# A change to a kernel

A Trainium2 kernel in raw Bass. Each change is traced through the code before it is run; then its result is given, and at the end why.

## The inputs

The reference program's inputs, by name, type and shape:

~~~text
x: float32 [12500, 256]
src: int32 [212500]
dst: int32 [212500]
edge_attr_64: float32 [212500, 64]
L0_gnn_W_message: float32 [320, 256]
L0_gnn_mlp_W0: float32 [256, 256]
L0_gnn_mlp_b0: float32 [256]
L0_gnn_mlp_W1: float32 [256, 256]
L0_gnn_mlp_b1: float32 [256]
L0_gnn_mlp_W2: float32 [256, 256]
L0_gnn_mlp_b2: float32 [256]
L0_gnn_ln_aggr_scale: float32 [256]
L0_gnn_ln_aggr_bias: float32 [256]
L0_gnn_ln_out_scale: float32 [256]
L0_gnn_ln_out_bias: float32 [256]
~~~

## The kernel

This version passes the check below. Parts that the changes do not touch are left out, as marked.

~~~python
import numpy as np
import concourse.bass as bass
from concourse import mybir
from contextlib import ExitStack
F32 = mybir.dt.float32
BF16 = mybir.dt.bfloat16
I32 = mybir.dt.int32
ALU = mybir.AluOpType
ACT = mybir.ActivationFunctionType
AX = mybir.AxisListType
P = 128
D = 256
DE = 64
F = D + DE
GT = 1664
G = 8
RG = 8
OG = 4
# ... lines 19 to 24 stand in the diff
EPS = 1e-6
def sizes(n_nodes, n_edges):
    nb = -(-n_nodes // P)
    per_load = max(k for k in range(1, 8) if nb % k == 0)
    return nb, (per_load, -(-n_edges // P)), -(-n_edges // (P * GT)) * GT
def build(nc, x, src, dst, edges, w_message, w_mlp, feature_params, row_params, out, NB, XB, T):
    NG = T // G
    RT = RG * G
    ROUNDS = NG // RG
# ... lines 34 to 47 stand in the diff
    h_table = nc.dram_tensor("h_table", (NB * P, D), F32, kind="Internal").ap()
    dump = nc.dram_tensor("dump", (P, D), F32, kind="Internal").ap()
    x_blocks = x.rearrange("(b p) d -> p b d", p=P)
    h_blocks = h_table.rearrange("(b p) d -> p b d", p=P)
    x_rows = x.rearrange("(p b) d -> p b d", p=P)
    h_rows = h_table.rearrange("(p b) d -> p b d", p=P)
    out_blocks = out.rearrange("(b p) d -> p b d", p=P)
    ctx = ExitStack()
    with ctx:
# ... lines 57 to 60 left out
        def sem(name):
            return ctx.enter_context(nc.semaphore(name))
        steer = sb("steer", [1, NG, W], I32)
        ring = sb("ring", [P, RT, F])
        ring_flat = ring[:, :, :].rearrange("p t f -> p (t f)")
        E_, D_, C_, B_, A_ = range(LAG)
        def in_ring(first, n):
            return [ring[:, first + k, 0:D] for k in range(n)]
# ... lines 69 to 71 left out
        w_end, scaled_end, o_end = in_ring(20, LAG), in_ring(25, LAG), in_ring(30, LAG)
        ST_end = ring_flat[:, 36 * F:36 * F + 3 * P].rearrange("p (c n) -> p c n", n=P)
        few = ring_flat[:, 40 * F:40 * F + 140].rearrange("p (j k) -> p j k", k=20)
        stats_end, mv_end = few[:, :, 0:6], few[:, :, 6:8]
        var_end, std_end, ry_end, rt_end, ru_end, rstd_end = (few[:, :, 8 + k] for k in range(6))
        onehot = sb("onehot", [P, OG * G, P])
        close_hot = sb("close_hot", [P, P])
        src_all = sb("src_all", [P, NG, G], I32)
        dst_f = sb("dst_f", [P, T])
        dst_rel = sb("dst_rel", [P, T + AHEAD * G])
# ... lines 82 to 88 stand in the diff
        last_i = flat[:, T:2 * T].bitcast(I32)
        below = dst_rel[:, 0:T]
        visit_rows = sb("visit_rows", [P, 7, D])
        rel = visit_rows[:, :, :].rearrange("p j f -> p (j f)")[:, 0:T]
        zero_w = sb("zero_w", [P, P], BF16)
        zero_row = sb("zero_row", [P, F], BF16)
        iota_i = sb("iota_i", [P, P], I32)
        iota = sb("iota", [P, P])
        lane_i = sb("lane_i", [P, 1], I32)
        lane = sb("lane", [P, 1])
        block_start_i = sb("block_start_i", [P, NB], I32)
        block_start = sb("block_start", [P, NB])
        parity_i = sb("parity_i", [1, NB], I32)
# ... lines 102 to 104 left out
        visit_sel = sb("visit_sel", [1, NB], I32)
        whole_f = sb("whole_f", [1, 4])
        whole = sb("whole", [1, 4], I32)
        spans = sb("spans", [P, NG])
        widest = sb("widest", [P, 1])
        highest = sb("highest", [P, 1])
        wrong = sb("wrong", [P, 2])
# ... lines 112 to 115 left out
        ok_i = sb("ok_i", [P, 1], I32)
        opened_ok = sb("opened_ok", [1, NG])
        blk_sum = sb("blk_sum", [1, NG])
        at_f = sb("at_f", [1, NG])
        at_g = sb("at_g", [1, NG])
# ... lines 121 to 130 left out
        wm = sb("wm", [P, 3, D])
        wl = sb("wl", [P, 3, 2, D])
        fp = sb("fp", [P, 4, 2])
        rows = sb("rows", [P, 3 * D])
        b2_row = rows[:, 2 * D:3 * D]
        S_cur = sb("S_cur", [P, F])
        ST = sb("ST", [P, 3, P])
        h_in = sb("h_in", [P, D])
# ... lines 139 to 142 left out
        z = sb("z", [P, D])
# ... lines 144 to 149 left out
        o = sb("o", [P, D])
# ... lines 151 to 162 left out
        agg = agg_bank[:, 0:D]
        back = agg_bank[:, D:2 * D]
        zT = z_bank[:, 0:D]
        n_wrong_at = y_bank[:, D:D + 2]
        y = [z_bank[:, D:2 * D], y_bank[:, 0:D]]
        r = [r_bank[:, k * D:(k + 1) * D] for k in range(2)]
        agg_end = {B_: r_bank[:, 0:D], A_: acc_banks[:, 0, 0:D]}
        zT_end = {B_: acc_banks[:, 1, 0:D], A_: st_bank[:, 0:D]}
        y0_end = {B_: acc_banks[:, 1, D:2 * D], A_: st_bank[:, D:2 * D]}
        y1_end = {C_: y_bank[:, 0:D], B_: z_bank[:, D:2 * D], A_: acc_banks[:, 0, 0:D]}
# ... lines 173 to 180 stand in the diff
        raw_src_in = sem("raw_src_in")
        params_in = sem("params_in")
        iotas = sem("iotas")
        setup_step = sem("setup_step")
        lasts_ready = sem("lasts_ready")
        blocks_ready = sem("blocks_ready")
        dst_ready = sem("dst_ready")
        rel_ready = sem("rel_ready")
        wrong_ready = sem("wrong_ready")
        wrong_counted = sem("wrong_counted")
        x_stats_ready = sem("x_stats_ready")
        x_moments_ready = sem("x_moments_ready")
        x_std_ready = sem("x_std_ready")
        x_step = sem("x_step")
        x_norm_ready = sem("x_norm_ready")
        h_ready = sem("h_ready")
        w2_ready = sem("w2_ready")
# ... lines 198 to 209 stand in the diff
        h_in_in = sem("h_in_in")
        late_in = sem("late_in")
        block_closed = sem("block_closed")
        block_saved = sem("block_saved")
        st_done = sem("st_done")
        ST_ready = sem("ST_ready")
        agg_ready = sem("agg_ready")
        back_ready = sem("back_ready")
        moments_ready = sem("moments_ready")
# ... lines 219 to 230 left out
        end_rows_in = sem("end_rows_in")
# ... lines 232 to 249 left out
        engines = ExitStack()
        block = engines.enter_context(nc.Block())
        steer_flat = steer[:, :, :].rearrange("a g n -> a (g n)")
        def registers(eng, n):
            return [eng.alloc_register(f"number{i}_of_{n}") for i in range(n)]
        def numbers(eng, regs, table, start, *tops):
            eng.load(regs, table[0:1, bass.ds(start, len(regs))])
            return [eng.snap(r, min_val=0, max_val=tops[min(k, len(tops) - 1)]) for k, r in enumerate(regs)]
        def floored(eng, to, n):
            eng.reg_alu(to, n, 0, ALU.max)
            return eng.snap(to, min_val=0, max_val=NB - 1)
# ... lines 261 to 305 stand in the diff
                    at = numbers(nc.sync, row_regs, rows_flat, i * P + c * BY_ROW, NB * P - 1)
                    for q in range(BY_ROW):
# ... lines 308 to 326 stand in the diff
                sp.dma_start(out_blocks[:, NB - LAG + b, :], o_end[b]).then_inc(end_stored, 16)
            sp.wait_ge(out_stored, 16 * (NB + 1))
        @block.gpsimd
        def _(pool):
            nc.gpsimd.iota(iota_i[:, :], pattern=[[1, P]], base=0, channel_multiplier=0)
# ... lines 332 to 364 stand in the diff
        def open_acc(at):
            return nc.tensor.matmul(acc_of(at), zero_w[:, :], zero_row[:, :], start=True, stop=True, skip_group_check=True)
        def layer_matmuls(layer, u, to):
            for c in range(2):
                for k in range(2):
                    mm = nc.tensor.matmul(to[:, c * P:(c + 1) * P], wl[:, layer, k, c * P:(c + 1) * P],
                                          u[:, k * P:(k + 1) * P], start=(k == 0), stop=(k == 1))
            return mm
        def transposed(z, to):
# ... lines 374 to 376 left out
        def aggregated(ST, to):
            for c in range(3):
                m = min(P, F - c * P)
                mm = nc.tensor.matmul(to, ST[0:m, c, :], wm[0:m, c, :], start=(c == 0), stop=(c == 2))
            return mm
        def last_layer(u, to):
            for k in range(2):
                mm = nc.tensor.matmul(to, u[:, k * P:(k + 1) * P], wl[:, 2, k, :], start=(k == 0), stop=(k == 1))
            return mm
        def sums_transposed():
            for c in range(3):
                m = min(P, F - c * P)
                t = nc.tensor.transpose(st_bank[0:m, c * P:(c + 1) * P], S_cur[:, c * P:c * P + m], ident[:, :])
            return t
        def pe_visit(pe, n, sel, close):
# ... lines 392 to 402 left out
            open_acc(sel)
# ... lines 404 to 438 left out
        @block.tensor
        def _(pe):
            pe.wait_ge(wrong_ready, 2)
            nc.tensor.matmul(n_wrong_at, ones[:, :], wrong[:, :], start=True, stop=True).then_inc(wrong_counted, 1)
            pe.wait_ge(tables, 1)
            whole_regs = registers(nc.tensor, 3)
            visit_reg, tail_reg = nc.tensor.alloc_register("visit"), nc.tensor.alloc_register("tail")
            passes, tail, tail_sel = numbers(nc.tensor, whole_regs, whole, 0, NB)
            tail = floored(nc.tensor, tail_reg, whole_regs[1])
# ... lines 448 to 499 stand in the diff
                tile(tiles - 1).then_inc(group_free, 1)
            def close_pass():
                nc.tensor.matmul(acc_of(nc.s_assert_within(tail_sel, 0, 1)), zero_w[:, :], zero_row[:, :], start=False,
                                 stop=True, skip_group_check=True).then_inc(block_closed, 1)
            def end_pass(p):
# ... lines 505 to 515 stand in the diff
                with nc.tensor.Fori(1, passes) as p:
                    end_pass(p - 1)
                    with nc.tensor.Fori(0, ROUNDS) as i:
                        for k in range(RG):
                            group(p, i, k, "later")
                pe_end(pe, close_pass)
        def normalised_T(zT, uT):
            for c in range(2):
                op = nc.scalar.activation(uT[:, c * P:(c + 1) * P], zT[:, c * P:(c + 1) * P], ACT.Identity,
                                          scale=fp[:, 2, c:c + 1], bias=fp[:, 3, c:c + 1])
            return op
        def relu_of(layer, y, r):
            for c in range(2):
                op = nc.scalar.activation(r[:, c * P:(c + 1) * P], y[:, c * P:(c + 1) * P], ACT.Relu,
                                          bias=fp[:, layer, c:c + 1])
            return op
        def sums_copied(ST):
            nc.scalar.activation(ST[:, 0:2, :].rearrange("p c n -> p (c n)"), st_bank[:, 0:2 * P], ACT.Copy)
            return nc.scalar.activation(ST[0:DE, 2, :], st_bank[0:DE, 2 * P:3 * P], ACT.Copy)
        def act_visit(act, n, sel, load_at, late_at, store):
            act.wait_ge(moments_ready, n + 1)
            nc.scalar.activation(std[:, :], mv[:, :, 1], ACT.Sqrt, bias=eps[:, 0:1]).then_inc(std_ready, 1)
            act.dma_start(h_in[:, :], h_blocks[:, bass.ds(load_at, 1), :].rearrange("p b d -> p (b d)")).then_inc(h_in_in, 16)
            act.dma_start(h_late[:, :], h_blocks[:, bass.ds(late_at, 1), :].rearrange("p b d -> p (b d)")).then_inc(late_in, 16)
            act.dma_start(x_late[:, :], x_blocks[:, bass.ds(late_at, 1), :].rearrange("p b d -> p (b d)")).then_inc(late_in, 16)
# ... lines 541 to 543 left out
            nc.scalar.activation(S_cur[:, :], acc_of(sel), ACT.Copy).then_inc(block_saved, 1)
# ... lines 545 to 551 left out
        def act_end(act, sel, store):
            def roots(count, first, n):
                act.wait_ge(end_moments, count)
                nc.scalar.activation(std_end[:, first:first + n], mv_end[:, first:first + n, 1], ACT.Sqrt,
                                     bias=eps[:, 0:1]).then_inc(end_std, 1)
            act.wait_ge(moments_ready, NB)
            nc.scalar.activation(std[:, :], mv[:, :, 1], ACT.Sqrt, bias=eps[:, 0:1]).then_inc(std_ready, 1)
            act.wait_ge(block_closed, NB)
            nc.scalar.activation(S_cur[:, :], acc_of(sel), ACT.Copy).then_inc(block_saved, 1)
# ... lines 561 to 586 left out
        @block.scalar
        def _(act):
            nc.scalar.preload_act_table(ACT.Sqrt)
            def x_root(u):
                wide = XB if UNITS[u][0] == "chunk" else G
                act.wait_ge(x_moments_ready, u + 1)
                nc.scalar.activation(x_std[:, u % 2, 0:wide], x_mv[:, u % 2, 0:wide, 1], ACT.Sqrt,
                                     bias=x_eps[:, 0:1]).then_inc(x_std_ready, 1)
            def x_to_h(u):
# ... lines 596 to 630 stand in the diff
            for n in range(LAG):
                sel = numbers(nc.scalar, sel_reg, visit_sel, n, 1)[0]
                act_visit(act, n, sel, max(n - 1, 0), max(n - 4, 0), dump)
            with nc.scalar.Fori(LAG, NB - 1) as n:
                sel = numbers(nc.scalar, sel_reg, visit_sel, n, 1)[0]
                act_visit(act, n, sel, n - 1, n - 4, row(n - LAG))
            sel = numbers(nc.scalar, sel_reg, visit_sel, NB - 1, 1)[0]
            act_end(act, sel, row(NB - 1 - LAG))
        def dve_visit(dve, n, close=None):
            def stepped(k):
                steps = nc.vector.compute_val(n * STEPS + k)
# ... lines 642 to 684 left out
        def dve_end(dve):
# ... lines 686 to 690 left out
            def need(count):
                dve.wait_ge(end_step, count)
# ... lines 693 to 696 left out
            def roots(count, first, n, between=()):
                js = slice(first, first + n)
                dve.wait_ge(end_moments, count)
                step(nc.vector.tensor_scalar(var_end[:, js], mv_end[:, js, 1], EPS, None, ALU.add))
                dve.wait_ge(end_std, count)
                inverse_at = step(nc.vector.reciprocal(ry_end[:, js], std_end[:, js]))
                for j, b in between:
                    scale(j, b)
# ... lines 705 to 711 left out
            def scale(j, b):
                return step(nc.vector.scalar_tensor_tensor(scaled_end[b], w_end[b], mv_end[:, j, 0:1], out_scale,
                                                           ALU.subtract, ALU.mult))
            def finish(j, b):
                nc.vector.scalar_tensor_tensor(o_end[b], scaled_end[b], rstd_end[:, j:j + 1], x_end[:, b, :],
                                               ALU.mult, ALU.add).then_inc(end_out, 1)
            def residual(j, b):
                dve.wait_ge(end_agg, 1 if b == B_ else 2)
                op = nc.vector.scalar_tensor_tensor(v_end[b], agg_end[b], 0.0, h_end[:, b, :], ALU.max, ALU.add)
# ... lines 721 to 743 left out
            scaled_at = scale(1, E_)
# ... lines 745 to 757 left out
            scaled_at = scale(3, D_)
# ... lines 759 to 773 left out
            scale(4, C_)
# ... lines 775 to 778 left out
        def _(dve):
# ... lines 780 to 785 left out
            nc.vector.memset(highest[:, :], -float(P - 1))
            nc.vector.memset(eps[:, :], EPS)
            nc.vector.memset(blk[:, 0:1], 0.0)
            nc.vector.memset(ones[:, :], 1.0)
            nc.vector.memset(zero_w[:, :], 0.0).then_inc(group_free, RG)
# ... lines 791 to 799 left out
            def x_scale(u, k):
                s, wide = u % 2, slice(0, XB if UNITS[u][0] == "chunk" else G)
# ... lines 802 to 806 left out
                elif k == 1:
                    dve.wait_ge(x_step, u * 4 + 1)
                    nc.vector.tensor_tensor(x_t[:, wide], x_y[:, wide], x_var[:, wide], ALU.mult).then_inc(x_step, 1)
                elif k == 2:
                    dve.wait_ge(x_step, u * 4 + 2)
                    nc.vector.scalar_tensor_tensor(x_u[:, wide], x_t[:, wide], -0.5, x_y[:, wide], ALU.mult, ALU.mult).then_inc(x_step, 1)
                elif k == 3:
# ... lines 814 to 816 left out
                elif k == 4:
                    dve.wait_ge(x_step, u * 4 + 4)
                    nc.vector.scalar_tensor_tensor(x_shift[:, s, wide], x_mv[:, s, wide, 0], -1.0, x_rstd[:, s, wide],
                                                   ALU.mult, ALU.mult).then_inc(x_norm_ready, 1)
            def x_aggregate(u):
                dve.wait_ge(x_stats_ready, u + 1)
                if u >= 2:
                    dve.wait_ge(x_norm_ready, u - 1)
                for k in range(XB if UNITS[u][0] == "chunk" else G):
                    op = nc.vector.bn_aggr(x_mv[:, u % 2, k, :], x_stats[:, u % 2, k, :])
                op.then_inc(x_moments_ready, 1)
            def x_moments(u):
# ... lines 829 to 842 stand in the diff
                    if u >= 1 and k == 0:
                        x_aggregate(u - 1)
                    if k >= 2 and left:
                        x_scale(u - 1, left.pop(0))
                for k in left:
                    x_scale(u - 1, k)
            def x_finish():
                x_aggregate(len(UNITS) - 1)
                for k in range(5):
                    x_scale(len(UNITS) - 1, k)
            def cast_iotas():
# ... lines 854 to 860 left out
            def shift_lasts():
                dve.wait_ge(last_in, 16)
                nc.vector.tensor_scalar(last_i[:, :], last_i[:, :], P.bit_length() - 1, None, ALU.arith_shift_right).then_inc(lasts_ready, 1)
            def check_keys():
                dve.wait_ge(blocks_ready, 1)
                dve.wait_ge(dst_ready, 1)
                nc.vector.scalar_tensor_tensor(rel[:, :], blk[:, 1:T + 1], -float(P), dst_f[:, :], ALU.mult, ALU.add)
                nc.vector.scalar_tensor_tensor(below[:, :], blk[:, 0:T], -float(P), dst_f[:, :], ALU.mult, ALU.add).then_inc(rel_ready, 1)
                step(nc.vector.tensor_tensor(spans[:, :], blk[:, G:T + 1:G], blk[:, 0:T:G], ALU.subtract))
                step(nc.vector.tensor_reduce(widest[:, :], spans[:, :], AX.X, ALU.max))
                nc.vector.tensor_scalar(narrow[:, :], widest[:, :], 1.0, None, ALU.is_le)
            def relative_keys():
# ... lines 873 to 877 left out
                step(nc.vector.scalar_tensor_tensor(dst_rel[:, 0:T], blk[:, 1:T + 1], per_block[:, 0:1], dst_f[:, :], ALU.mult, ALU.add))
                nc.vector.tensor_scalar(dst_rel[:, T:T + AHEAD * G], dst_rel[:, 0:AHEAD * G], -float(P), None, ALU.add).then_inc(keys_ready, 1)
            by_group = blk[0:1, 1:T + 1].rearrange("a (g q) -> a g q", q=G)
            opened = blk[0:1, 0:T:G]
            def column(at):
                return at.rearrange("a (g q) -> a g q", q=1)
            def closing_places():
# ... lines 885 to 889 left out
            def steering():
                nc.vector.tensor_scalar(steer[:, :, 0:G], last_i[0:1, :].rearrange("a (g q) -> a g q", q=G), 1, ok_i[0:1, 0:1], ALU.bitwise_and, ALU.bitwise_and)
                nc.vector.tensor_scalar(steer[:, :, AT:AT + 1], column(at_g[:, :]), ok[0:1, 0:1], 0.0, ALU.mult, ALU.max)
                nc.vector.tensor_scalar(steer[:, :, VSEL:VSEL + 1], steer[:, :, VISIT:VISIT + 1], 1, None, ALU.bitwise_and)
                nc.vector.scalar_tensor_tensor(steer[:, :, CLOSES:CLOSES + 1], column(blk[0:1, G:T + 1:G]), ok[0:1, 0:1],
# ... lines 895 to 900 left out
                nc.vector.tensor_copy(whole[:, :], whole_f[:, :]).then_inc(tables, 1)
            def second_layer():
                dve.wait_ge(params_in, PARAMS)
                for k in range(2):
                    op = nc.vector.tensor_tensor(wl[:, 2, k, k * P:(k + 1) * P], wl[:, 2, k, k * P:(k + 1) * P], ident[:, :], ALU.add)
                op.then_inc(w2_ready, 1)
            def first_onehots(a):
                dve.wait_ge(keys_ready, 1)
# ... lines 909 to 927 stand in the diff
            dve.wait_ge(rows_ready, 1)
            whole_regs = registers(nc.vector, 2)
            visit_reg, tail_reg = nc.vector.alloc_register("visit"), nc.vector.alloc_register("tail")
            passes, tail = numbers(nc.vector, whole_regs, whole, 0, NB)
            tail = floored(nc.vector, tail_reg, whole_regs[1])
            regs = registers(nc.vector, W - AT)
            def group(p, i, k):
                g = i * RG + k
                at, _, closes, _ = numbers(nc.vector, regs, steer_flat, g * W + AT, G - 1, 1, T)
                visit = floored(nc.vector, visit_reg, regs[VISIT - AT])
                def close():
                    nc.vector.tensor_scalar(close_hot[:, :], iota[:, :],
                                            block_start[:, bass.ds(visit, 1)],
                                            dst_f[:, bass.ds(g * G + at, 1)],
                                            ALU.add, ALU.is_equal).then_inc(close_ready, 1)
                with nc.vector.If(closes > 0):
                    dve_visit(dve, visit, close)
                    nc.vector.nop()
                dve.wait_ge(group_free, p * NG + g + 1 + AHEAD + RG - OG)
                for j in range(G):
                    op = nc.vector.tensor_scalar(onehot[:, ((k + AHEAD) % OG) * G + j, :], iota[:, :],
                                                 dst_rel[:, bass.ds((g + AHEAD) * G + j, 1)], None, ALU.is_equal)
                op.then_inc(onehots, 1)
            with nc.Fori(0, ROUNDS, engines=[mybir.EngineType.DVE], hint_back_edge=True) as i:
                for k in range(RG):
                    group(0, i, k)
            dve.wait_ge(end_rows_in, 32)
            for b in range(LAG):
                nc.vector.tensor_tensor(hb_end[:, b, :], h_end[:, b, :], b2_row, ALU.add)
                op = nc.vector.tensor_tensor(x_end[:, b, :], x_end[:, b, :], rows[:, D:2 * D], ALU.add)
            op.then_inc(end_rows_ready, 1)
            dve_visit(dve, nc.s_assert_within(tail + 0, 0, NB - 1))
            with nc.vector.If(passes < 2):
                dve_end(dve)
            with nc.vector.Else():
                with nc.vector.Fori(1, passes) as p:
                    ends = nc.vector.compute_val(p * NG + AHEAD)
# ... lines 965 to 967 left out
                    keys = nc.vector.compute_val(p + 1)
                    dve.wait_ge(tables, 1)
                    dve.wait_ge(keys_ready, keys)
                    with nc.Fori(0, ROUNDS, engines=[mybir.EngineType.DVE], hint_back_edge=True) as i:
                        for k in range(RG):
                            group(p, i, k)
                    dve_visit(dve, nc.s_assert_within(p + tail, 0, NB - 1))
                dve_end(dve)
        engines.close()
        nc.sync.wait_ge(end_stored, 16 * LAG)
def kernel(**inputs):
# ... lines 979 to 982 left out
    n_nodes, n_edges = a["x"].shape[0], a["src"].shape[0]
    NB, XB, T = sizes(n_nodes, n_edges)
    NG = T // GT
    x = np.zeros((NB * P, D), a["x"].dtype)
    x[:n_nodes] = a["x"]
    src = np.zeros(T * P, a["src"].dtype)
    src[:n_edges] = a["src"]
    dst = np.full(T * P, NB * P - 1, a["dst"].dtype)
    dst[:n_edges] = a["dst"]
    edges = np.zeros((T * P, DE), a["edge_attr_64"].dtype)
    edges[:n_edges] = a["edge_attr_64"]
    wrap = list(range(NG)) + [0]
    src, edges = src.reshape(NG, GT, P), edges.reshape(NG, GT, P, DE)
    by_feature = np.stack([a[L + n] for n in ("mlp_b0", "mlp_b1", "ln_aggr_scale", "ln_aggr_bias")])
    arrays = {
        "x": x,
        "src": np.ascontiguousarray(src[wrap].transpose(0, 2, 1)),
        "dst": np.ascontiguousarray(dst.reshape(T, P).T),
        "edges": np.ascontiguousarray(edges[wrap].transpose(0, 2, 1, 3)),
        "w_message": np.ascontiguousarray(a[L + "W_message"]),
        "w_mlp": np.concatenate([a[L + f"mlp_W{i}"] for i in range(3)]),
        "feature_params": np.ascontiguousarray(by_feature.reshape(4, 2, P).transpose(2, 0, 1)),
        "row_params": np.concatenate([a[L + "ln_out_scale"], a[L + "ln_out_bias"], a[L + "mlp_b2"]]),
    }
    nc = bacc.Bacc("TRN2", target_bir_lowering=False, num_devices=1)
    args = {n: nc.dram_tensor(n, v.shape, mybir.dt.from_np(v.dtype), kind="ExternalInput").ap() for n, v in arrays.items()}
    out = nc.dram_tensor("out", (NB * P, D), F32, kind="ExternalOutput").ap()
    build(nc, **args, out=out, NB=NB, XB=XB, T=T)
    got = run_bass_kernel_spmd(nc, [arrays], core_ids=[0])
    return got.results[0]["out"][:n_nodes]
~~~

## The check

Each version is built for the chip and then run in the instruction-level simulator with its race detector on. The run must end, and the outputs must be finite and agree with the reference within bounds. A version can fail by a data race, a semaphore race, a deadlock, NaN or inf, wrong values, a read of memory that it has not written, or a refusal by the build. The simulator fills memory that was never written with NaN and refuses most reads of bytes that still belong to an earlier tile. The race detector takes semaphore waits and drains, with what follows from them, as order. Queue order serves between TensorE's matmuls and transposes, except in the row-tile case below; on another engine it does not order a compute instruction's write after an earlier compute instruction's read, whatever the distance. It also counts as data races, when nothing orders them, two engines on one PSUM bank and 32-partition quadrant, reads included; two matmuls from different row tiles of one tiling mode into one bank and quadrant; and two Pool instructions in which different Q7 cores both read or both write the same 16 partitions, the cores being counted from each operand's start partition. A wait on an engine's compute instruction covers its earlier compute instructions. Most reads of SBUF or PSUM bytes last written under another tensor's name are refused, padding included.

## Change 1, to the kernel above

~~~diff
--- before.py
+++ after.py
@@ -19,6 +19,9 @@
 PT = 2
 BY_ROW = 32
 XS = 5
+IN_RING = 4
+AT_ONCE = 6
+EG = 0
 AHEAD = 2
 LAG = 5
 EPS_IN = 1e-5
@@ -34,14 +37,22 @@
     XB, real = XB
     ENDS = min(max(real - (NG - 1) * G, 1), G)
     NX = NB // XB
+    RAWS = RG + EG
+    MID = (NG - RAWS - 1) // RG
+    TAIL = NG - RAWS - MID * RG
+    LATE = RG - TAIL
     UNITS = []
     for n in range(NX):
         UNITS.append(("chunk", n))
-        if n < NX - 1 and (NX - n) % 2 == 0 and NX - n <= 6:
+        if n >= NX - 9 and n != NX - 2:
             UNITS.append(("raw", sum(kind == "raw" for kind, _ in UNITS)))
-    UNITS += [("raw", k) for k in range(sum(kind == "raw" for kind, _ in UNITS), RG)]
-    EARLY = UNITS.index(("raw", 1))
+    UNITS += [("raw", k) for k in range(sum(kind == "raw" for kind, _ in UNITS), RAWS)]
     WIDE = max(XB, G)
+    def buffer_of(n):
+        return n if n < IN_RING else IN_RING + (n - IN_RING) % XS
+    def use_of(n):
+        return 1 if n < IN_RING else (n - IN_RING) // XS + 1
+    USES = [sum(buffer_of(n) == s for n in range(NX)) for s in range(IN_RING + XS)]
     PAIRS = G // PT
     AT, VSEL, CLOSES, VISIT, W = G, G + 1, G + 2, G + 3, G + 4
     PARAMS = 16 * 5
@@ -82,7 +93,16 @@
         blk = sb("blk", [P, T + 1])
         xs = sb("xs", [P, XS, XB, D])
         h_end, x_end, hb_end = xs[:, 2, 0:LAG, :], xs[:, 3, 0:LAG, :], xs[:, 4, 0:LAG, :]
-        rows_flat = xs[0:1, 0:2, :, :].rearrange("p s b d -> p (s b d)")[:, 0:ROUNDS * P].bitcast(I32)
+        xs_flat = xs[:, :, :, :].rearrange("p s b d -> p (s b d)")
+        extra = xs_flat[:, 0:max(EG, 1) * G * F].rearrange("p (t f) -> p t f", f=F)
+        rows_flat = xs_flat[0:1, 3 * XB * D:3 * XB * D + ROUNDS * P].bitcast(I32)
+        def staged(n):
+            if n >= IN_RING:
+                return xs[:, (n - IN_RING) % XS, :, :]
+            first = (RG - IN_RING + n) * G * F
+            return ring_flat[:, first:first + XB * D].rearrange("p (b d) -> p b d", d=D)
+        def raw_tile(n, j):
+            return ring[:, n * G + j, :] if n < RG else extra[:, (n - RG) * G + j, :]
         row_src = rows_flat.rearrange("a (i p) -> a i p", p=P)
         flat = onehot[:, :, :].rearrange("p j f -> p (j f)")
         dst_i = flat[:, 0:T].bitcast(I32)
@@ -173,8 +193,8 @@
         back_end = {E_: back, D_: agg, C_: acc_banks[:, 1, 0:D], B_: z_bank[:, 0:D], A_: st_bank[:, 0:D]}
         out_scale = row_bank[:, 0:D]
         out_bias = row_bank[:, D:2 * D]
-        x_in = [sem(f"x_in{i}") for i in range(XS)]
-        h_stored = [sem(f"h_stored{i}") for i in range(XS)]
+        x_in = [sem(f"x_in{i}") for i in range(IN_RING + XS)]
+        h_stored = [sem(f"h_stored{i}") for i in range(IN_RING + XS)]
         dst_in = sem("dst_in")
         last_in = sem("last_in")
         src_in = sem("src_in")
@@ -198,12 +218,13 @@
         rows_ready = sem("rows_ready")
         tables = sem("tables")
         keys_ready = sem("keys_ready")
-        raw_in = [sem(f"raw_in{k}") for k in range(RG)]
+        raw_in = [sem(f"raw_in{k}") for k in range(RAWS)]
         raw_ready = sem("raw_ready")
         row_src_in = sem("row_src_in")
         rows_in = [sem(f"rows_in{c}") for c in range(P // BY_ROW)]
         gathered = [sem(f"gathered{q}") for q in range(RG * PAIRS)]
         edges_in = [sem(f"edges_in{k}") for k in range(RG)]
+        extra_edges_in = [sem(f"extra_edges_in{e}") for e in range(EG)]
         group_free = sem("group_free")
         onehots = sem("onehots")
         close_ready = sem("close_ready")
@@ -261,45 +282,55 @@
         @block.sync
         def _(sp):
             def load_x(n):
-                sp.dma_start(xs[:, n % XS, :, :], x_rows[:, n * XB:(n + 1) * XB, :]).then_inc(x_in[n % XS], 16)
-            def load_edges(k, i, count):
+                sp.dma_start(staged(n), x_rows[:, n * XB:(n + 1) * XB, :]).then_inc(x_in[buffer_of(n)], 16)
+            def load_edges(k, g, count):
                 sp.wait_ge(group_free, count)
-                sp.dma_start(ring[:, k * G:(k + 1) * G, D:F], edges[0, :, bass.ds((i * RG + k) * G, G), :]
+                sp.dma_start(ring[:, k * G:(k + 1) * G, D:F], edges[0, :, bass.ds(g * G, G), :]
                              ).then_inc(edges_in[k], 16)
+            def load_extra_edges(e):
+                sp.dma_start(extra[:, e * G:(e + 1) * G, D:F], edges[0, :, (RG + e) * G:(RG + e + 1) * G, :]
+                             ).then_inc(extra_edges_in[e], 16)
             def load_src(semaphore, first, end):
                 sp.dma_start(src_all[:, first:end, :].rearrange("p g j -> p (g j)"), src[0, :, first * G:end * G]
                              ).then_inc(semaphore, 16)
-            load_src(raw_src_in, 0, RG)
-            load_x(0)
-            load_x(1)
+            def load_params():
+                sp.dma_start(rows[:, :], row_params.partition_broadcast(P)).then_inc(params_in, 16)
+                sp.dma_start(fp[:, :, :], feature_params).then_inc(params_in, 16)
+                sp.dma_start(wl[:, :, :, :].rearrange("p l c n -> p (l c) n"),
+                             w_mlp.rearrange("(k p) n -> p k n", p=P)).then_inc(params_in, 16)
+                sp.dma_start(wm[:, 0:2, :], w_message[0:D, :].rearrange("(c p) n -> p c n", p=P)).then_inc(params_in, 16)
+                sp.dma_start(wm[0:DE, 2, :], w_message[D:F, :]).then_inc(params_in, 16)
+            load_src(raw_src_in, 0, RAWS)
+            for n in range(3):
+                load_x(n)
             sp.dma_start(last_i[:, :], dst[P - 1:P, :].partition_broadcast(P)).then_inc(last_in, 16)
             sp.dma_start(dst_i[:, :], dst).then_inc(dst_in, 16)
-            for n in range(2, XS):
+            for n in range(3, AT_ONCE):
                 load_x(n)
             for n in range(NX):
-                s = n % XS
                 sp.wait_ge(h_ready, n + 1)
-                sp.dma_start(h_rows[:, n * XB:(n + 1) * XB, :], xs[:, s, :, :]).then_inc(h_stored[s], 16)
-                if n in (NX - 4, NX - 2):
-                    load_edges((n - NX + 4) // 2, 0, (n - NX + 4) // 2 + 1)
-                if n == NX - 3:
-                    load_src(src_in, RG, NG)
-                if n >= 1 and n - 1 + XS < NX:
-                    sp.wait_ge(h_stored[(n - 1) % XS], 16 * ((n - 1) // XS + 1))
-                    load_x(n - 1 + XS)
-            sp.dma_start(rows[:, :], row_params.partition_broadcast(P)).then_inc(params_in, 16)
-            sp.dma_start(fp[:, :, :], feature_params).then_inc(params_in, 16)
-            sp.dma_start(wl[:, :, :, :].rearrange("p l c n -> p (l c) n"),
-                         w_mlp.rearrange("(k p) n -> p k n", p=P)).then_inc(params_in, 16)
-            sp.dma_start(wm[:, 0:2, :], w_message[0:D, :].rearrange("(c p) n -> p c n", p=P)).then_inc(params_in, 16)
-            sp.dma_start(wm[0:DE, 2, :], w_message[D:F, :]).then_inc(params_in, 16)
+                sp.dma_start(h_rows[:, n * XB:(n + 1) * XB, :], staged(n)).then_inc(h_stored[buffer_of(n)], 16)
+                if n + AT_ONCE < IN_RING + XS:
+                    load_x(n + AT_ONCE)
+                elif IN_RING + XS <= n + 3 < NX:
+                    sp.wait_ge(h_stored[buffer_of(n + 3)], 16 * (use_of(n + 3) - 1))
+                    load_x(n + 3)
+                if n == NX - 4:
+                    load_src(src_in, RAWS, NG)
+                if n in (NX - 3, NX - 2):
+                    load_edges(n - NX + 3, n - NX + 3, n - NX + 4)
+            load_params()
             for k in range(2, RG):
-                load_edges(k, 0, k + 1)
-            for s in range(XS):
-                sp.wait_ge(h_stored[s], 16 * len(range(s, NX, XS)))
-            for i in range(1, ROUNDS - 1):
-                sp.dma_start(row_src[:, i, :], src[0:1, :, i * RT + RT - 1], allow_slow_non_contiguous=True).then_inc(row_src_in, 16)
-            sp.wait_ge(row_src_in, 16 * (ROUNDS - 2))
+                if k >= RG - IN_RING:
+                    sp.wait_ge(h_stored[k - RG + IN_RING], 16)
+                load_edges(k, k, k + 1)
+            for s in range(IN_RING + XS):
+                sp.wait_ge(h_stored[s], 16 * USES[s])
+            for e in range(EG):
+                load_extra_edges(e)
+            for i in range(1, MID + 1):
+                sp.dma_start(row_src[:, i, :], src[0:1, :, i * RT + RT - 1 + EG * G], allow_slow_non_contiguous=True).then_inc(row_src_in, 16)
+            sp.wait_ge(row_src_in, 16 * MID)
             row_regs = registers(nc.sync, BY_ROW)
             def load_rows(i):
                 for c in range(P // BY_ROW):
@@ -308,19 +339,22 @@
                         lane_at = c * BY_ROW + q
                         sp.dma_start(ring[lane_at:lane_at + 1, RT - 1, 0:D], h_table[bass.ds(at[q], 1), :]
                                      ).then_inc(rows_in[c], 16)
-            with nc.Fori(1, ROUNDS - 1, engines=[mybir.EngineType.SP], hint_back_edge=True) as i:
+            with nc.Fori(1, MID + 1, engines=[mybir.EngineType.SP], hint_back_edge=True) as i:
                 for k in range(RG):
-                    load_edges(k, i, i * RG + k + 1)
+                    load_edges(k, i * RG + k + EG, i * RG + k + EG + 1)
                 load_rows(i)
-            for k in range(RG):
-                load_edges(k, ROUNDS - 1, (ROUNDS - 1) * RG + k + 1)
+            sp.dma_start(h_end, h_blocks[:, NB - LAG:NB, :]).then_inc(end_rows_in, 16)
+            sp.dma_start(x_end, x_blocks[:, NB - LAG:NB, :]).then_inc(end_rows_in, 16)
+            for k in range(TAIL):
+                g = NG - TAIL + k
+                load_edges(k, g, g + 1)
             sp.wait_ge(tables, 1)
             passes = numbers(nc.sync, registers(nc.sync, 1), whole, 0, NB)[0]
             with nc.sync.If(passes > 1):
                 with nc.sync.Fori(1, passes) as p:
                     with nc.sync.Fori(0, ROUNDS) as i:
                         for k in range(RG):
-                            load_edges(k, i, p * NG + i * RG + k + 1)
+                            load_edges(k, i * RG + k, p * NG + i * RG + k + 1 + LATE)
                 nc.sync.nop()
             for k, b in enumerate((E_, D_, C_, B_, A_)):
                 sp.wait_ge(end_out, k + 1)
@@ -332,33 +366,50 @@
             nc.gpsimd.iota(lane_i[:, :], pattern=[[1, 1]], base=0, channel_multiplier=1)
             nc.gpsimd.iota(parity_i[:, :], pattern=[[1, NB]], base=0, channel_multiplier=0)
             nc.gpsimd.iota(block_start_i[:, :], pattern=[[P, NB]], base=0, channel_multiplier=0).then_inc(iotas, 1)
-            def gather(g, rows, semaphores, count=G):
+            def gather(g, k, rows, semaphores, count=G):
                 for j in range(count):
                     nc.gpsimd.indirect_dma_start(
-                        out=ring[:, g % RG * G + j, 0:D], out_offset=None, in_=rows,
+                        out=ring[:, k * G + j, 0:D], out_offset=None, in_=rows,
                         in_offset=bass.IndirectOffsetOnAxis(ap=src_all[:, g, j:j + 1], axis=0),
                     ).then_inc(semaphores[j // PT], 16)
-            def landed(g):
-                return gathered[g % RG * PAIRS:(g % RG + 1) * PAIRS]
+            def gather_extra(e):
+                staged_until = -1
+                for j in range(e * G, (e + 1) * G):
+                    s = ((j + 1) * F - 1) // (XB * D)
+                    if s > staged_until:
+                        pool.wait_ge(h_stored[IN_RING + s], 16 * USES[IN_RING + s])
+                        staged_until = s
+                    nc.gpsimd.indirect_dma_start(
+                        out=extra[:, j, 0:D], out_offset=None, in_=x,
+                        in_offset=bass.IndirectOffsetOnAxis(ap=src_all[:, RG + e, j % G:j % G + 1], axis=0),
+                    ).then_inc(raw_in[RG + e], 16)
+            def landed(k):
+                return gathered[k * PAIRS:(k + 1) * PAIRS]
             pool.wait_ge(raw_src_in, 16)
-            for g in range(RG):
-                pool.wait_ge(group_free, g + 1)
-                gather(g, x, [raw_in[g]] * PAIRS)
+            for k in range(RG):
+                pool.wait_ge(group_free, k + 1)
+                if k >= RG - IN_RING:
+                    pool.wait_ge(h_stored[k - RG + IN_RING], 16)
+                gather(k, k, x, [raw_in[k]] * PAIRS)
+            for e in range(EG):
+                gather_extra(e)
             pool.wait_ge(src_in, 16)
-            for s in range(XS):
-                pool.wait_ge(h_stored[s], 16 * len(range(s, NX, XS)))
-            for g in range(RG, NG):
-                pool.wait_ge(group_free, g + 1)
-                gather(g, h_table, landed(g), ENDS if g == NG - 1 else G - 1 if g % RG == RG - 1 and g < NG - RG else G)
+            for s in range(IN_RING + XS):
+                pool.wait_ge(h_stored[s], 16 * USES[s])
+            for g in range(RAWS, NG):
+                k = (g - RAWS) % RG
+                pool.wait_ge(group_free, g + 1 - (EG if g < RAWS + RG else 0))
+                by_row = k == RG - 1 and g < NG - TAIL
+                gather(g, k, h_table, landed(k), ENDS if g == NG - 1 else G - 1 if by_row else G)
             pool.wait_ge(tables, 1)
             passes = numbers(nc.gpsimd, registers(nc.gpsimd, 1), whole, 0, NB)[0]
             with nc.gpsimd.If(passes > 1):
                 with nc.gpsimd.Fori(1, passes) as p:
                     for g in range(NG):
-                        freed = nc.gpsimd.compute_val(p * NG + g + 1)
+                        freed = nc.gpsimd.compute_val(p * NG + g + 1 + LATE)
                         pool.wait_ge(src_in, 16)
                         pool.wait_ge(group_free, freed)
-                        gather(g, h_table, landed(g))
+                        gather(g, g % RG, h_table, landed(g % RG))
                 nc.gpsimd.nop()
         def acc_of(at):
             return acc_banks[:, bass.ds(at, 1), 0:F].rearrange("p a f -> p (a f)")
@@ -448,52 +499,60 @@
             regs = registers(nc.tensor, W)
             for a in range(2):
                 open_acc(a)
-            def group(p, i, k, last_by, tiles=G):
-                g = i * RG + k
+            def group(p, i, k, fetched, tiles=G):
+                offset = {"raw": 0, "extra": RG, "SP": EG, "tail": EG, "later": 0}[fetched]
+                g = i * RG + k + offset
                 steered = numbers(nc.tensor, regs, steer_flat, g * W, *[1] * G, G - 1, 1, T)
                 closes, visit = steered[CLOSES], floored(nc.tensor, visit_reg, regs[VISIT])
-                pe.wait_ge(edges_in[k], (p * ROUNDS + i + 1) * 16)
+                hot = (k + offset) % OG * G
+                rhs = extra if fetched == "extra" else ring
+                uses = i if fetched in ("SP", "tail") else (p - 1) * ROUNDS + i + 1 + MID + (1 if k < TAIL else 0)
+                if fetched == "extra":
+                    pe.wait_ge(extra_edges_in[k], 16)
+                elif fetched == "raw":
+                    pe.wait_ge(edges_in[k], 16)
+                else:
+                    pe.wait_ge(edges_in[k], (uses + 1) * 16)
                 pe.wait_ge(onehots, p * NG + g + 1)
-                if last_by == "raw":
-                    pe.wait_ge(raw_ready, k + 1)
+                if fetched in ("raw", "extra"):
+                    pe.wait_ge(raw_ready, k + offset + 1)
                 def rows_of(j):
-                    rounds = p * ROUNDS + i
                     slot = k * G + j
                     pair = slot // PT
-                    if last_by == "raw":
+                    if fetched in ("raw", "extra"):
                         return
-                    if slot == RT - 1 and last_by == "SP":
+                    if slot == RT - 1 and fetched == "SP":
                         for c in range(P // BY_ROW):
-                            pe.wait_ge(rows_in[c], rounds * (16 * BY_ROW))
+                            pe.wait_ge(rows_in[c], uses * (16 * BY_ROW))
                         return
                     if slot % PT:
                         return
-                    if last_by == "SP" and pair == RG * PAIRS - 1:
-                        pe.wait_ge(gathered[pair], rounds * (16 * (PT - 1)))
+                    if fetched == "SP" and pair == RG * PAIRS - 1:
+                        pe.wait_ge(gathered[pair], uses * (16 * (PT - 1)))
                         return
                     short = 0
-                    if k == RG - 1 and last_by != "SP":
-                        short = PT - min(max(ENDS - j, 0), PT)
-                        if pair == RG * PAIRS - 1:
-                            short += ROUNDS - 2
-                    pe.wait_ge(gathered[pair], rounds * (16 * PT) - short * 16)
+                    if k == TAIL - 1 and fetched != "SP":
+                        short += PT - min(max(ENDS - j, 0), PT)
+                    if pair == RG * PAIRS - 1:
+                        short += MID
+                    pe.wait_ge(gathered[pair], uses * (16 * PT) - short * 16)
                 def tile(j):
                     at = steered[j]
-                    return nc.tensor.matmul(acc_of(at), onehot[:, (k % OG) * G + j, :], ring[:, k * G + j, :],
+                    return nc.tensor.matmul(acc_of(at), onehot[:, hot + j, :], rhs[:, k * G + j, :],
                                             start=False, stop=True, skip_group_check=True)
                 def close():
                     pe.wait_ge(close_ready, visit + 1)
                     at = steered[AT]
                     sel = steered[VSEL]
-                    rhs = ring[:, bass.ds(at + k * G, 1), :].rearrange("p a f -> p (a f)")
-                    nc.tensor.matmul(acc_of(sel), close_hot[:, :], rhs, start=False, stop=True,
+                    closing = rhs[:, bass.ds(at + k * G, 1), :].rearrange("p a f -> p (a f)")
+                    nc.tensor.matmul(acc_of(sel), close_hot[:, :], closing, start=False, stop=True,
                                      skip_group_check=True).then_inc(block_closed, 1)
                 for j in range(tiles - 1):
                     rows_of(j)
                     tile(j)
                 rows_of(tiles - 1)
                 with nc.tensor.If(closes > 0):
-                    if last_by == "raw":
+                    if fetched == "raw":
                         pe.wait_ge(params_in, PARAMS)
                         pe.wait_ge(w2_ready, 1)
                     pe_visit(pe, visit, steered[VSEL], close)
@@ -505,11 +564,13 @@
                 pe_visit(pe, nc.s_assert_within(p + tail, 0, NB - 1), nc.s_assert_within(tail_sel, 0, 1), close_pass)
             for k in range(RG):
                 group(0, 0, k, "raw")
-            with nc.Fori(1, ROUNDS - 1, engines=[mybir.EngineType.PE], hint_back_edge=True) as i:
+            for e in range(EG):
+                group(0, 0, e, "extra")
+            with nc.Fori(1, MID + 1, engines=[mybir.EngineType.PE], hint_back_edge=True) as i:
                 for k in range(RG):
                     group(0, i, k, "SP")
-            for k in range(RG):
-                group(0, ROUNDS - 1, k, "last", ENDS if k == RG - 1 else G)
+            for k in range(TAIL):
+                group(0, MID + 1, k, "tail", ENDS if k == TAIL - 1 else G)
             with nc.tensor.If(passes < 2):
                 pe_end(pe, close_pass)
             with nc.tensor.Else():
@@ -596,35 +657,40 @@
                 kind, n = UNITS[u]
                 act.wait_ge(x_norm_ready, u + 1)
                 for k in range(XB if kind == "chunk" else G):
-                    at = xs[:, n % XS, k, :] if kind == "chunk" else ring[:, n * G + k, 0:D]
+                    at = staged(n)[:, k, :] if kind == "chunk" else raw_tile(n, k)[:, 0:D]
                     op = nc.scalar.activation(at, at, ACT.Relu, scale=x_rstd[:, u % 2, k:k + 1], bias=x_shift[:, u % 2, k:k + 1])
                 op.then_inc(h_ready if kind == "chunk" else raw_ready, 1)
-            act.wait_ge(lasts_ready, 1)
-            nc.scalar.activation(blk[:, 1:T + 1], last_i[:, :], ACT.Copy).then_inc(blocks_ready, 1)
+            def blocks_of_tiles():
+                act.wait_ge(lasts_ready, 1)
+                nc.scalar.activation(blk[:, 1:T + 1], last_i[:, :], ACT.Copy).then_inc(blocks_ready, 1)
+            def destinations():
+                act.wait_ge(dst_in, 16)
+                nc.scalar.activation(dst_f[:, :], dst_i[:, :], ACT.Copy).then_inc(dst_ready, 1)
+            def wrong_keys():
+                act.wait_ge(rel_ready, 1)
+                nc.scalar.activation(rel[:, :], rel[:, :], ACT.Relu, bias=highest[:, 0:1],
+                                     accum_out=wrong[:, 0:1]).then_inc(wrong_ready, 1)
+                nc.scalar.activation(below[:, :], below[:, :], ACT.Relu, scale=-1.0,
+                                     accum_out=wrong[:, 1:2]).then_inc(wrong_ready, 1)
+            keys = {5: blocks_of_tiles, 6: destinations, 8: wrong_keys}
             x_root(0)
-            act.wait_ge(dst_in, 16)
-            nc.scalar.activation(dst_f[:, :], dst_i[:, :], ACT.Copy).then_inc(dst_ready, 1)
-            for u in range(1, len(UNITS)):
+            x_to_h(0)
+            x_root(1)
+            for u in range(2, len(UNITS)):
                 x_root(u)
-                if u == 2:
-                    act.wait_ge(rel_ready, 1)
-                    nc.scalar.activation(rel[:, :], rel[:, :], ACT.Relu, bias=highest[:, 0:1],
-                                         accum_out=wrong[:, 0:1]).then_inc(wrong_ready, 1)
-                    nc.scalar.activation(below[:, :], below[:, :], ACT.Relu, scale=-1.0,
-                                         accum_out=wrong[:, 1:2]).then_inc(wrong_ready, 1)
                 x_to_h(u - 1)
+                if u in keys:
+                    keys[u]()
             act.wait_ge(params_in, PARAMS)
             nc.scalar.activation(row_bank[:, :], rows[:, 0:2 * D], ACT.Copy).then_inc(rows_ready, 1)
-            for s in range(XS):
-                act.wait_ge(h_stored[s], 16 * len(range(s, NX, XS)))
+            for s in range(IN_RING + XS):
+                act.wait_ge(h_stored[s], 16 * USES[s])
             act.dma_start(h_in[:, :], h_blocks[:, 0, :]).then_inc(h_in_in, 16)
             act.dma_start(h_late[:, :], h_blocks[:, 0, :]).then_inc(late_in, 16)
             act.dma_start(x_late[:, :], x_blocks[:, 0, :]).then_inc(late_in, 16)
             act.dma_start(dump, o[:, :]).then_inc(out_stored, 16)
             x_to_h(len(UNITS) - 1)
             act.wait_ge(tables, 1)
-            act.dma_start(h_end, h_blocks[:, NB - LAG:NB, :]).then_inc(end_rows_in, 16)
-            act.dma_start(x_end, x_blocks[:, NB - LAG:NB, :]).then_inc(end_rows_in, 16)
             sel_reg = registers(nc.scalar, 1)
             def row(b):
                 return out_blocks[:, bass.ds(b, 1), :].rearrange("p b d -> p (b d)")
@@ -829,14 +895,14 @@
                 kind, n = UNITS[u]
                 count = XB if kind == "chunk" else G
                 if kind == "chunk":
-                    dve.wait_ge(x_in[n % XS], 16 * (n // XS + 1))
+                    dve.wait_ge(x_in[buffer_of(n)], 16 * use_of(n))
                 else:
                     dve.wait_ge(raw_in[n], 16 * G)
                 if u >= 2:
                     dve.wait_ge(x_moments_ready, u - 1)
                 left = [] if u == 0 else list(range(5))
                 for k in range(count):
-                    rows_at = xs[:, n % XS, k, :] if kind == "chunk" else ring[:, n * G + k, 0:D]
+                    rows_at = staged(n)[:, k, :] if kind == "chunk" else raw_tile(n, k)[:, 0:D]
                     op = nc.vector.bn_stats(x_stats[:, u % 2, k, :], rows_at)
                     if k == count - 1:
                         op.then_inc(x_stats_ready, 1)
@@ -909,19 +975,12 @@
                 for j in range(a * G, (a + 1) * G):
                     op = nc.vector.tensor_scalar(onehot[:, j, :], iota[:, :], dst_rel[:, j:j + 1], None, ALU.is_equal)
                 op.then_inc(onehots, 1)
-            parts = {0: cast_iotas, 1: check_keys, 3: relative_keys, 4: closing_places, 5: steering}
+            parts = {2: cast_iotas, 4: shift_lasts, 7: check_keys, 10: relative_keys, 11: closing_places, 12: steering,
+                     14: lambda: first_onehots(0), 16: lambda: first_onehots(1)}
             for u in range(len(UNITS)):
-                if u == EARLY:
-                    for late in range(u, max(parts) + 1):
-                        parts[late]()
-                    first_onehots(0)
-                elif u == EARLY + 2:
-                    first_onehots(1)
                 x_moments(u)
-                if u < EARLY and u in parts:
+                if u in parts:
                     parts[u]()
-                if u == 0:
-                    shift_lasts()
             second_layer()
             x_finish()
             dve.wait_ge(tables, 1)
~~~

### Trace

1. The hunks in order.
   - Constants: adds `IN_RING=4`, `AT_ONCE=6`, `EG=0`.
   - Geometry: adds `RAWS`, `MID`, `TAIL`, `LATE`, `buffer_of`, `use_of` and `USES`, and changes the chunk/raw order in `UNITS`.
   - Buffers: `rows_flat` moves to offset 3·XB·D of `xs`. `staged(n)` puts chunks 0..3 into `ring` groups 4..7. `extra` views the front of `xs`.
   - Semaphores: nine each of `x_in` and `h_stored`, `raw_in` by `RAWS`, an empty `extra_edges_in`.
   - SP: new x-load schedule, `load_params()` after the chunk loop, edge loads with `h_stored` waits, `h_end`/`x_end` loads moved here.
   - Pool: gathers by (g, k), with `h_stored` waits for k>=4.
   - PE: new counts for `edges_in`, `gathered` and `rows_in`.
   - ACT: key work moved to units 5, 6 and 8, `x_to_h(0)` before `x_root(1)`, end-row loads removed.
   - DVE: `x_moments` uses `staged`/`raw_tile`. `parts` has keys 2..16, `EARLY` is gone, and `second_layer()`, `x_finish()` stay after the loop.

2. Sizes. `flat` has 32·128 = 4096 elements and holds 2T, so T=1664, NG=208, ROUNDS=26. The old `rows_flat` needed 26·128=3328 elements out of 2·XB·256, so XB=7. RAWS=8, MID=199//8=24, TAIL=208-8-192=8, LATE=0. NX is NB/7. At n=2 the code issues `load_x(8)` unconditionally, so it is written for NX>=9. NX=14 serves as the example below.

3. Does the moved `rows_flat` fit? 3·1792=5376 plus 3328 is 8704, and `xs_flat` has 8960. It overlaps `x_end` (5376..6655) and `hb_end` (7168..8447) on partition 0. SP loads its registers from it, then issues row DMAs on `rows_in`. PE waits for those before its matmuls, and `group_free` follows. The x_end load overlaps rows i<=9 only, and SP's later waits such as `group_free >= 24*8+k+1` cover them. `hb_end` is written after DVE has waited for `group_free` 214, that is 206 groups done, which includes i=24's rows. Ordered.

4. Staging in the ring. Chunk n<4 starts at (4+n)·2560 and takes 1792 elements, inside ring group 4+n. Pool and `load_edges` both wait `h_stored[k-4] >= 16` for k>=4, and each of those semaphores has exactly one increment of 16. The raw overwrite is ordered after the store's read.

5. Loads of x. Chunks 0..5 are issued at once, and n=0,1,2 issue 6,7,8 into `xs` slots 2,3,4, unused so far. At n=6, `buffer_of(9)`=4 and `use_of(9)`=2, so SP waits `h_stored[4] >= 16`, chunk 4's store. At n=NX-4=10, chunk 13 goes to buffer 8 with use 2 and waits for chunk 8's store. DVE waits `16*use_of(n)` on the same buffer, and the next load on that semaphore needs the chunk's own `h_ready`. No semaphore race.

6. Could ACT be too slow to let chunk m load? For chunk m at unit u+1, DVE needs `x_in`. SP issues the load in iteration m-3, after `h_ready >= m-2`. ACT reaches `x_root(u)` only after `x_to_h(u-2)`. With only chunks there, unit u-2 is chunk m-3, exactly enough. With raws interleaved more chunks are done. That link closes.

7. Key preparation. DVE runs `shift_lasts` after `x_moments(4)`. ACT's `keys[5]` follows `x_root(5)`, which needs `x_moments(6)`, so `lasts_ready` is there. DVE's `check_keys` after `x_moments(7)` waits `dst_ready`. ACT gives it after `x_root(6)` and `x_to_h(5)`, whose inputs come from `x_moments(7)` and `x_moments(6)`. `keys[8]` waits `rel_ready`, from part 7. No cycle here.

8. `first_onehots(0)` writes flat elements 0..1023 (`dst_i`), read by ACT before `dst_ready`. `first_onehots(1)` reaches 1024..2047, into `last_i`, last read by `steering` at unit 12. By unit 16 DVE has waited on `x_moments_ready` increments made after steering, and a wait on an engine's compute instruction covers its earlier compute instructions.

9. The end of `UNITS`. The condition is `n >= NX - 9 and n != NX - 2`. For NX=14, n=5..11 and 13 get raws, eight in all, so the appended list `range(8, 8)` is empty. The tail reads chunk 11 (17), raw 6 (18), chunk 12 (19), chunk 13 (20), raw 7 (21). There are 22 units, and the last chunk is next to last. In the old order raws 3..7 all followed the last chunk.

10. When does ACT produce the last `h_ready`? `for u in range(2, len(UNITS)): x_root(u); x_to_h(u - 1)`. Chunk 13 is unit 20, so its `x_to_h(20)` is issued in trip u=21, after `x_root(21)`. That executes `act.wait_ge(x_moments_ready, u + 1)`, a wait for 22.

11. Who raises `x_moments_ready` to 22? `x_moments(u)` calls `x_aggregate(u - 1)` at k=0, so the unit loop ends with aggregates 0..20, a count of 21. The 22nd is `x_aggregate(len(UNITS) - 1)` inside `x_finish()`. DVE's order is `second_layer()` and then `x_finish()`.

12. What does `second_layer` wait for? `dve.wait_ge(params_in, PARAMS)` with PARAMS=80. All five increments of 16 are in `load_params()` on SP. SP calls it only after `for n in range(NX)`, whose last trip begins `sp.wait_ge(h_ready, n + 1)`, here 14. Only chunk units increment `h_ready`, so 14 needs `x_to_h(20)`.

13. Is the cycle complete? SP waits for `h_ready` 14 from ACT. ACT waits for `x_moments_ready` 22 from DVE. DVE waits for `params_in` 80 from SP. None has another source in the printed lines, and the waits sit in each queue ahead of the needed increment. The old tail had later raw units, so the last chunk was finished while the DVE loop still ran, and parameters could load before `second_layer`. For any NX>=9 the new tail is the same: chunk NX-1, raw 7. Timing does not matter, so the hang is certain.

14. Remaining places, briefly. The PE counts for "SP" use `(i+1)*16` and `i*16*PT`, the old values at p=0. For "tail" i=MID+1=25, with MID=24 short in the last pair, as ROUNDS-2 gave. For later passes `uses` = (p-1)·26+i+1+24+1 = p·26+i, as before. These agree, and no steering pass runs before the cycle blocks.

15. Weighing. The new accesses to `ring`, `xs` and `rows_flat` are covered by `h_stored`, `rows_in` and `group_free`. The three-engine wait cycle is met on every schedule, before the main edge loop of PE can complete. The forecast is a deadlock.

Verdict before the run: it deadlocks (chance of passing: 3 in 100).

### Result

The version deadlocked.

~~~text
DeadlockException: Deadlock detected!
simulate(): machine quiescent with 16 timeline(s) still parked — deadlock:
  core 0 I-106: parked on SemWait { wait: SyncWait { sync_type: semaphore, id: 136, ant_name: Some("h_ready"), wait_mode: sem_ge_imm, wait_value: Some(14), wait_reg: None }, receive_overhead_ns: 0 }
  core 0 I-12624: parked on SemWait { wait: SyncWait { sync_type: semaphore, id: 189, ant_name: Some("edges_in2"), wait_mode: sem_ge_imm, wait_value: Some(16), wait_reg: None }, receive_overhead_ns: 12 }
  core 0 I-1551: parked on SemWait { wait: SyncWait { sync_type: semaphore, id: 117, ant_name: Some("h_stored8"), wait_mode: sem_ge_imm, wait_value: Some(32), wait_reg: None }, receive_overhead_ns: 8 }
  core 0 I-17255: parked on SemWait { wait: SyncWait { sync_type: semaphore, id: 132, ant_name: Some("x_moments_ready"), wait_mode: sem_ge_imm, wait_value: Some(22), wait_reg: None }, receive_overhead_ns: 8 }
[cut]
~~~

## Trying a fix

Steps 10 to 13 found it: `h_ready` 14 is SP's wait, `x_moments_ready` 22 is ACT's in `x_root(21)`, and the third link is DVE's `params_in` 80, presumably in the cut part. `h_stored8` 32 and `edges_in2` 16 follow from SP's halt. The final aggregate must precede DVE's parameter wait.

~~~diff
--- before.py
+++ after.py
@@ -982,6 +982,6 @@
                 if u in parts:
                     parts[u]()
+            x_finish()
             second_layer()
-            x_finish()
             dve.wait_ge(tables, 1)
             dve.wait_ge(rows_ready, 1)
~~~

`x_finish()` needs only statistics and ACT's roots. Its aggregate brings `x_moments_ready` to 22, so ACT passes `x_root(21)`, issues chunk 13's last increment of `h_ready`, and SP loads the parameters that `second_layer()` awaits. No count or buffer changes, and PE still waits for `w2_ready`. The remaining risk is a second fault hidden behind the early halt: the end rows now overlap `rows_flat`, and left-out lines may order them less well than step 3 concludes. Chance of passing: 85 in 100.

The patched version passed the check.

The pass confirms that the reorder removes the deadlock and that no second fault was hidden in the simulator; the patched version was not run on a chip. It cures the fault and gives up only `second_layer()` running ahead of the last unit's scaling. "Must" is too strong: an earlier `load_params()` would also serve. That `x_finish()` needs only statistics and ACT's roots rests partly on left-out lines of `x_scale`.

## Why change 1 failed

The deciding rule comes from the code: an engine must not meet a wait that depends, through the other engines, on an increment standing later in its own queue. The passing kernel had the two calls in the same order, but raws 3 to 7 followed the last chunk, so the last `h_ready` came while DVE's unit loop still ran. A chip would hang too: the Trainium skill's "Debugging Trainium Hangs" names unsatisfiable semaphore waits as a usual cause.

The trace in hindsight. Steps 9 to 13 decided it. The NX=14 taken as an example is confirmed by the message. Step 14 is false in "no steering pass runs before the cycle blocks": `parts` runs `steering` after unit 12, and DVE blocks only at `second_layer()`, after unit 21. The values XB=7, MID=24, TAIL=8 and 22 units hold on a recount. The pass of the patched version supports steps 3 to 8 in the simulator.

To carry over. When a change reorders pipelined units or moves loads behind a loop, list what the last unit still needs after the loop, and check that no wait in front of that remaining work depends on it, directly or through the other engines.
